# A change to a kernel

A Trainium2 kernel in raw Bass for eight cores. Each change is traced through the code before it is run; then its result is given, and at the end why.

## The inputs

From the reference program:

~~~python
kernel_name = 'mk_adj_resnorm_d1_adj_256_2a7fae'
_drawn_inputs = setup_inputs
def setup_inputs(seed: int = 0):
    np.random.seed(seed)
    _w = jnp.asarray
    def _rec_inputs():
        import jax
        import jax.numpy as jnp
        _gk = jax.random.key(seed)
        x = -0.0005207 + 1.001 * jax.random.normal(jax.random.fold_in(_gk, 1), (8, 2048, 256), jnp.float32)
        _w = (1.0 + jnp.arange(2048, dtype=jnp.float32)) ** -0.5
        _w = _w / _w.mean()
        _pij = jnp.clip(0.0078125 * _w[:, None] * _w[None, :], 0.0, 1.0)
        _a = jax.random.uniform(jax.random.fold_in(_gk, 2), (8, 2048, 2048)) < _pij
        adj = _a.astype(jnp.int32)
        return x, adj
    x, adj = _rec_inputs()
    def _L0_gnn_setup():
        import jax, jax.numpy as jnp
        import numpy as np
        B, N, D = (8, 1024, 256)
        H, HO = (4, 64)
        T = 5
        NEG = -1000000000.0
        EPS = 1e-06
        key = jax.random.key(seed)
        ks = jax.random.split(key, 6)
        nodes_embed = jax.random.normal(ks[0], (B, N, D), dtype=jnp.float32)
        node_adj = jax.random.randint(ks[1], (B, N, N), 0, T + 1)
        W = jax.random.normal(ks[2], (H, D, HO), dtype=jnp.float32) * (1.0 / np.sqrt(D))
        a_src = jax.random.normal(ks[3], (H, T, HO), dtype=jnp.float32) * 0.1
        a_dst = jax.random.normal(ks[4], (H, T, HO), dtype=jnp.float32) * 0.1
        bias = jnp.zeros((H, HO), dtype=jnp.float32)
        ln_gamma = jnp.ones((H, HO), dtype=jnp.float32)
        ln_beta = jnp.zeros((H, HO), dtype=jnp.float32)
        return {'nodes_embed': nodes_embed, 'node_adj': node_adj, 'W': W, 'a_src': a_src, 'a_dst': a_dst, 'bias': bias, 'ln_gamma': ln_gamma, 'ln_beta': ln_beta}
    _L0_gnn_all = _L0_gnn_setup()
    _L0_gnn_in = {k: v for k, v in _L0_gnn_all.items() if k in ('W', 'a_src', 'a_dst', 'bias', 'ln_gamma', 'ln_beta', )}
    del _L0_gnn_all
    return {
        "x": x,
        "adj": adj,
        "L0_gnn_W": _L0_gnn_in["W"],
        "L0_gnn_a_src": _L0_gnn_in["a_src"],
        "L0_gnn_a_dst": _L0_gnn_in["a_dst"],
        "L0_gnn_bias": _L0_gnn_in["bias"],
        "L0_gnn_ln_gamma": _L0_gnn_in["ln_gamma"],
        "L0_gnn_ln_beta": _L0_gnn_in["ln_beta"],
    }
def setup_inputs(seed=0):
    import zlib
    import numpy as np
    out = dict(_drawn_inputs(seed))
    spreads = {'L0_gnn_bias': (0.0, 0.1), 'L0_gnn_ln_gamma': (1.0, 0.2), 'L0_gnn_ln_beta': (0.0, 0.1)}
    factors = {}
    for name, (base, spread) in spreads.items():
        noise = np.random.default_rng([zlib.crc32(name.encode()), seed]).standard_normal(out[name].shape)
        drawn = base * np.exp(spread * noise) if base else spread * noise
        out[name] = jnp.asarray(drawn.astype(out[name].dtype))
    for name, factor in factors.items():
        out[name] = (out[name] * factor).astype(out[name].dtype)
    return out
~~~

## The kernel

This version passes the check below. Parts that the changes do not touch are left out, as marked.

~~~python
import numpy as np
from contextlib import ExitStack
import concourse.bass as bass
from concourse import mybir
F32 = mybir.dt.float32
F16 = mybir.dt.float16
BF16 = mybir.dt.bfloat16
F8 = mybir.dt.float8e4
U32 = mybir.dt.uint32
I32 = mybir.dt.int32
ALU = mybir.AluOpType
ACT = mybir.ActivationFunctionType
AX = mybir.AxisListType
CORES = 8
P = 128
EDGE4 = 0x38383838
NOT_EDGE4 = 0xC7C7C7C7
BIG = 2.0 ** 100
QUANTUM = 1.5 * 2.0 ** -40
SCALE = 4096.0
TINY = 2.0 ** -90
SLOPE = 0.01
EPS_HEAD = 1e-6
EPS_OUT = 1e-5
NEG = -1e9
SPAN_LIMIT = 11.0
LOW_LIMIT = 60.0
SIZE_LIMIT = 1e6
H_LIMIT = 15.9
HALVES = 2
WARM_BEATS = 80
ORDER = [(half, h) for half in range(2) for h in range(4)]
FEATURE_ORDER = list(range(8, 16)) + list(range(8))
OPERAND_ORDER = (0, 2, 1, 3)
MASK_SLOTS = 4
UNIT_STEPS = 28
OUT_STEPS = 4
FIRST_STORES = 16 * 4
class Steps:
    def __init__(self, sem):
        self.sem, self.base, self.n = sem, 0, 0
    def rebase(self, base):
        self.base, self.n = base, 0
    def chain(self, eng, ins):
        ins.then_inc(self.sem, 1)
        self.n += 1
        eng.wait_ge(self.sem, self.base + self.n)
def wait(eng, sem, value):
    if value > 0:
        eng.wait_ge(sem, value)
def adj_resnorm(nc, x, adj, x_cols, adj_cols, w, w_rows, w_cols, a_cols, a_src, a_dst, bias, gamma, beta, out):
    with nc.sbuf_tensor("flag", [1, 1], I32) as flag, nc.semaphore("y_out") as stored:
        fast_pass(nc, flag, stored, x, x_cols, adj_cols, w_rows, w_cols, a_cols, bias, gamma, beta, out)
        general_pass(nc, flag, stored, x, adj, w, a_src, a_dst, bias, gamma, beta, out)
def fast_pass(nc, flag, y_out, x, x_cols, adj_cols, w_rows, w_cols, a_cols, bias, gamma, beta, out):
    _, N, D = x.shape
    H, HO = gamma.shape
    KB = D // P
    TILES = N // P
    Q = TILES // 4
    HALF = N // HALVES
    HT = HALF // P
    UNITS = HALVES * H
    E1 = HO + 1
    SC = 2 * H
    WE = D + SC
    assert (N, D, H, HO) == (2048, 256, 4, 64) and TILES * SC == P
    TAIL = [(0, 4), (4, 4)]
    ctx = ExitStack()
    with ctx:
        def sb(name, shape, dt=F32):
            return ctx.enter_context(nc.sbuf_tensor(name, shape, dt))
        def sem(name):
            return ctx.enter_context(nc.semaphore(name))
        Mt = sb("Mt", [P, HALVES, Q, HALF, 4], F8)
        Gm = sb("Gm", [P, MASK_SLOTS, HALF, 4], F8)
        Lm = sb("Lm", [P, MASK_SLOTS, HALF, 4], F8)
        Us = sb("Us", [P, Q, HALF, 4], F8)
        Xh = [sb(f"Xh{i}", [P, TILES, 4 * E1], F16) for i in range(H)]
        sB = sb("sB", [P, H, HALF])
        hx = sb("hx", [P, TILES, H, E1])
        xT = sb("xT", [P, Q, KB, 512])
        xr = xT[:].rearrange("p q k i -> p (q k i)").rearrange("p (t d) -> p t d", d=D)
        low = sb("low", [P, HT, E1])
        Tt = sb("Tt", [P, TILES // 2, E1])
        We = sb("We", [P, KB, WE])
        wc = sb("wc", [P, H // 2, D])
        aa = sb("aa", [P, H // 2, 2])
        ac = sb("ac", [P, H // 2, 4])
        ones = sb("ones", [P, P], BF16)
        ident = sb("ident", [P, P])
        rowsS = sb("rowsS", [P, P])
        dd = sb("dd", [P, H, TILES])
        sm = sb("sm", [P, H, TILES])
        hf = sb("hf", [P, H, E1])
        hpart = sb("hpart", [P, H, E1], BF16)
        hs = sb("hs", [P, H, E1], BF16)
        gammaB = sb("gammaB", [P, D])
        betaB = sb("betaB", [P, D])
        biasB = sb("biasB", [P, D])
        sd = sb("sd", [P, H, 2, TILES])
        dpos = sb("dpos", [P, H, TILES])
        Bx = sb("Bx", [P, 2, H, TILES])
        rowf = sb("rowf", [P, H, TILES])
        pm = sb("pm", [P, 2 * SC])
        mx = sb("mx", [2 * SC, 1])
        mmb = sb("mmb", [P, 2 * SC])
        rd = sb("rd", [P, HT])
        st = sb("st", [P, HT, 6])
        mv1 = sb("mv1", [P, UNITS, HT, 2])
        rs1 = sb("rs1", [P, UNITS, HT])
        st2 = sb("st2", [P, HT, 12])
        mv = sb("mv", [P, HT, 2])
        mvt = sb("mvt", [P, HT, 2])
        mvh = sb("mvh", [P, HT, 2])
        rs2 = sb("rs2", [P, HT])
        rst = sb("rst", [P, HT])
        rsh = sb("rsh", [P, HT])
        nmr = sb("nmr", [P, 2, HT])
        epsH = sb("epsH", [P, 1])
        epsO = sb("epsO", [P, 1])
        primed = sb("primed", [P, 1])
        xpart = sb("xpart", [P, KB, Q])
        xtot = sb("xtot", [P, KB])
        place = sb("place", [P, 3])
        seen = sb("seen", [P, HALF], U32)
        viol = sb("viol", [P, 4])
        guard = sb("guard", [P, 16])
        acc = ctx.enter_context(nc.psum_tensor("acc", [P, 8, 512], F32))
        tiles = acc[:].rearrange("p b (t e) -> p (b t) e", t=2)
        SPREAD, MISC = 4, 6
        rows_d = nc.dram_tensor("score_rows", [P, P], F32).ap()
        w_in = sem("w_in")
        we_in = sem("we_in")
        a_in = sem("a_in")
        const_in = sem("const_in")
        x_in = [sem(f"x_in{j}") for j in range(Q)]
        adj_in = [sem(f"adj_in{m}") for m in range(HALVES * Q)]
        rows_out = sem("rows_out")
        sB_in = [sem(f"sB_in{n}") for n in range(UNITS)]
        xr_in = [sem(f"xr_in{i}") for i in range(HALVES)]
        made = sem("made")
# ... lines 143 to 159 left out
        mx_spread = sem("mx_spread")
        sd_turned = sem("sd_turned")
        rows_set = sem("rows_set")
        mean_full = sem("mean_full")
        hs_done = sem("hs_done")
        dd_done = sem("dd_done")
        exp_done = sem("exp_done")
        bx_done = sem("bx_done")
        x_prep0 = sem("x_prep0")
        x_prep = sem("x_prep")
        u_done = sem("u_done")
        gl_done = sem("gl_done")
        used = sem("used")
        acc_free = sem("acc_free")
        var1 = sem("var1")
        std1 = sem("std1")
        ln1 = sem("ln1")
        res = sem("res")
        var2 = sem("var2")
        std2 = sem("std2")
        varh = sem("varh")
        stdh = sem("stdh")
        vart = sem("vart")
        stdt = sem("stdt")
        nm_done = sem("nm_done")
        y_done = sem("y_done")
        y_last = sem("y_last")
        v_step = sem("v_step")
        p_step = sem("p_step")
        flag_in = sem("flag_in")
        flag_sum = sem("flag_sum")
        flag_set = sem("flag_set")
        def words(t, i, w):
            return t[:, i:i + w].rearrange("p w i c -> p (w i c)").bitcast(U32)
        def edge_words(m, w=1):
            return words(Mt[:, m // Q], m % Q, w)
        def rows_of(t):
            return t[0].rearrange("(t p) d -> p t d", p=P)
        block = ctx.enter_context(nc.Block())
        @block.sync
        def _(sp):
            sp.dma_start(aa[:], a_cols.rearrange("i e g s -> (i e) g s")).then_inc(a_in, 16)
            for j in range(2):
                sp.dma_start(xT[:, j], x_cols[j]).then_inc(x_in[j], 16)
            sp.dma_start(We[:, :, 0:D], w_rows).then_inc(we_in, 16)
            for j in range(2, Q):
                sp.dma_start(xT[:, j], x_cols[j]).then_inc(x_in[j], 16)
            for dst, src in ((biasB, bias), (gammaB, gamma), (betaB, beta)):
                sp.dma_start(dst[:], src.rearrange("(o h) e -> o (h e)", o=1).to_broadcast([P, D])).then_inc(const_in, 16)
            sp.wait_ge(rows_set, 1)
            sp.dma_start(rows_d, rowsS[:]).then_inc(rows_out, 16)
            sp.wait_ge(rows_out, 16)
            flat = rows_d.rearrange("(h s t) p -> h s (t p)", h=H, s=2)
            def load_scores(n):
                half, h = ORDER[n]
                if n >= H:
                    sp.wait_ge(u_done, 4 * (n - H) + 4)
                src = flat[h, 0:1, half * HALF:(half + 1) * HALF]
                sp.dma_start(sB[:, h, :], src.to_broadcast([P, HALF])).then_inc(sB_in[n], 16)
            for n in range(2, H):
                load_scores(n)
            sp.wait_ge(h_full, TILES)
            sp.wait_ge(sB_full, 4)
            sp.wait_ge(x_summed, Q)
            for half in range(HALVES):
                sp.wait_ge(adj_in[2 * half + 5], 16)
                sp.dma_start(xr[:, half * HT:(half + 1) * HT, :], rows_of(x)[:, half * HT:(half + 1) * HT, :]
                             ).then_inc(xr_in[half], 16)
            for n in range(H, UNITS):
                load_scores(n)
            def store(ready, value, t0, nt):
                sp.wait_ge(ready, value)
                sp.dma_start(rows_of(out)[:, t0:t0 + nt, :], xr[:, t0:t0 + nt, :]).then_inc(y_out, 16)
            store(y_done, 1, 0, HT)
            store(y_done, 2, HT, 4)
            store(y_last, 1, HT + 4, 2)
            store(y_last, 2, HT + 6, 2)
        @block.gpsimd
        def _(pool):
            ps = Steps(p_step)
            G = nc.gpsimd
            def chain(ins):
                ps.chain(pool, ins)
            chain(G.memset(ident[:], 0.0))
            G.affine_select(out=ident[:], in_=ident[:], compare_op=ALU.not_equal, fill=1.0,
                            base=0, pattern=[[-1, P]], channel_multiplier=1).then_inc(made, 1)
            pool.wait_ge(made, 1)
            def load_edges(m):
                pool.dma_start(Mt[:, m // Q, m % Q], adj_cols[m]).then_inc(adj_in[m], 16)
            def operands(h, j, t0, nt):
                ts = slice(t0, t0 + nt)
                t = Tt[:, 0:nt]
                hi, lo = Xh[h][:, ts, 2 * E1 * j:2 * E1 * j + E1], Xh[h][:, ts, 2 * E1 * j + E1:2 * E1 * (j + 1)]
                factors = Bx[:, j, h, ts].unsqueeze(2).to_broadcast([P, nt, E1])
                chain(G.tensor_tensor(t, hx[:, ts, h, :], factors, ALU.mult))
                chain(G.tensor_scalar(hi, t, 1.0, 0.0, ALU.mult, ALU.add))
                return G.tensor_tensor(lo, t, hi, ALU.subtract)
            def residual_in(half):
                pool.wait_ge(xr_in[half], 16)
                for t in range(half * HT, (half + 1) * HT, 2):
                    v = xr[:, t:t + 2, :]
                    chain(G.tensor_tensor(v, v, betaB[:].unsqueeze(1).to_broadcast([P, 2, D]), ALU.add))
            def head_apply(n):
                half, h = ORDER[n]
                shape = [P, HT, HO]
                pool.wait_ge(ln1, n + 1)
                v = hx[:, half * HT:(half + 1) * HT, h, 0:HO]
                y = xr[:, half * HT:(half + 1) * HT, h * HO:(h + 1) * HO]
                chain(G.tensor_tensor(v, v, mv1[:, n, :, 0:1].to_broadcast(shape), ALU.subtract))
                chain(G.tensor_tensor(v, v, rs1[:, n].unsqueeze(2).to_broadcast(shape), ALU.mult))
                chain(G.tensor_tensor(v, v, gammaB[:, h * HO:(h + 1) * HO].unsqueeze(1).to_broadcast(shape), ALU.mult))
                G.tensor_tensor(y, y, v, ALU.add).then_inc(res, 1)
            pool.wait_ge(x_in[2], 16)
            for m in range(4):
                load_edges(m)
            pool.wait_ge(bx_done, 1)
            for i, q in enumerate(OPERAND_ORDER):
                pool.wait_ge(h_out, FEATURE_ORDER.index(4 * q + 3) + 1)
                chain(operands(0, 0, 4 * q, 4))
                operands(0, 1, 4 * q, 4).then_inc(x_prep0, 1)
                pool.wait_ge(x_prep0, i + 1)
            for h in range(1, H):
                for g in range(2):
                    if h < 3:
                        load_edges(2 + 2 * h + g)
                    chain(operands(h, 0, 8 * g, 8))
                    operands(h, 1, 8 * g, 8).then_inc(x_prep, 1)
                    pool.wait_ge(x_prep, 2 * (h - 1) + g + 1)
            pool.wait_ge(const_in, 16 * 3)
            residual_in(0)
            for n in range(4):
                head_apply(n)
            residual_in(1)
            for n in range(4, UNITS - 1):
                head_apply(n)
        @block.scalar
        def _(act):
            act.dma_start(wc[:], w_cols).then_inc(w_in, 16)
            def sum_features(j):
                act.wait_ge(x_in[j], 16)
                junk = Gm[:, j].rearrange("p i c -> p (i c)").bitcast(F32).rearrange("p (k i) -> p k i", k=KB)
                for kb in range(KB):
                    last = nc.scalar.activation(junk[:, kb], xT[:, j, kb, :], ACT.Copy,
                                                accum_out=xpart[:, kb, j:j + 1])
                last.then_inc(x_summed, 1)
            def compare(n, q):
                h, k = ORDER[n][1], 4 * n + q
                if n == 0:
                    act.wait_ge(d_done, q + 1)
                if q == 0:
                    if n < 2:
                        act.wait_ge(sB_set, 2 * n + 2)
                    else:
                        act.wait_ge(sB_in[n], 16)
                wait(act, gl_done, k - 3)
                for c in range(4):
                    last = nc.scalar.activation(Us[:, q, :, c], sB[:, h, :], ACT.Relu,
                                                bias=dpos[:, h, 4 * q + c:4 * q + c + 1], scale=BIG, saturate=False)
                last.then_inc(u_done, 1)
            def deviation(src, dst, src_sem, dst_sem, value, eps):
                act.wait_ge(src_sem, value)
                nc.scalar.activation(dst, src, ACT.Sqrt, bias=eps[:, 0:1], scale=1.0).then_inc(dst_sem, 1)
            def head_deviation(n):
                deviation(mv1[:, n, :, 1], rs1[:, n], var1, std1, n + 1, epsH)
            def normalise(half, t0, nt, rs, value):
                act.wait_ge(nm_done, value)
                for t in range(t0, t0 + nt):
                    v = xr[:, half * HT + t, :]
                    last = nc.scalar.activation(v, v, ACT.Identity, bias=nmr[:, half, t:t + 1], scale=rs[:, t:t + 1])
                last.then_inc(y_done, 1)
            act.wait_ge(dset, 1)
            nc.scalar.activation(primed[:], epsH[:], ACT.Exp)
            for j in range(Q - 1):
                sum_features(j)
            for n in range(UNITS):
                for q in range(Q):
                    compare(n, q)
                    if (n, q) == (0, 0):
                        sum_features(Q - 1)
                    if (n, q) == (0, 2):
                        act.wait_ge(dd_done, 1)
                        for dst, src, scale in ((Bx[:, 0], dd[:], 1.0), (Bx[:, 1], dd[:], SLOPE), (rowf[:], sm[:], SLOPE - 1.0)):
                            nc.scalar.activation(dst, src, ACT.Exp, scale=scale).then_inc(exp_done, 1)
                    if 2 <= n < 7 and q == 3:
                        head_deviation(n - 2)
                    if (n, q) == (7, 2):
                        head_deviation(5)
                        deviation(mv[:, :, 1], rs2[:], var2, std2, 1, epsO)
            head_deviation(6)
            normalise(0, 0, HT, rs2, 1)
            for g, (t0, nt) in enumerate(TAIL):
                deviation(mvh[:, t0:t0 + nt, 1], rsh[:, t0:t0 + nt], varh, stdh, g + 1, epsH)
                deviation(mvt[:, t0:t0 + nt, 1], rst[:, t0:t0 + nt], vart, stdt, g + 1, epsO)
                if g == 0:
                    normalise(1, t0, nt, rst, 2)
        @block.tensor
        def _(pe):
            pe.wait_ge(ones_set, 1)
            for _ in range(WARM_BEATS):
                nc.tensor.matmul(acc[:, MISC + 1, 0:P], ones[:], ones[:], start=True, stop=True)
            pe.wait_ge(w_in, 16)
            pe.wait_ge(ac_set, 2)
            for kb in range(KB):
                for g in range(H // 2):
                    at = SC * kb + 4 * g
                    last = nc.tensor.matmul(acc[:, MISC, at:at + 4], wc[:, g, kb * P:(kb + 1) * P], ac[:, g, :],
                                            start=True, stop=True)
            last.then_inc(ws_full, 1)
            pe.wait_ge(ws_done, 1)
            def spread_scores(h, c):
                pe.wait_ge(x_in[c], 16)
                for kb in range(KB):
                    w = We[:, kb, D + 2 * h:D + 2 * h + 1].to_broadcast([P, P])
                    last = nc.tensor.matmul(acc[:, SPREAD + c, :], w, xT[:, c, kb, :], start=(kb == 0), stop=(kb == KB - 1))
                last.then_inc(sB_full, 1)
            def scores(q):
                pe.wait_ge(x_in[q], 16)
                for c in range(4):
                    for kb in range(KB):
                        last = nc.tensor.matmul(acc[:, MISC + q % 2, c * SC:(c + 1) * SC], xT[:, q, kb, c * P:(c + 1) * P],
                                                We[:, kb, D:WE], start=(kb == 0), stop=(kb == KB - 1))
                last.then_inc(s_full, 1)
            def project(i):
                t = FEATURE_ORDER[i]
                cols = WE if t >= HT else D
                wait(pe, h_out, i - 3)
                pe.wait_ge(x_in[t // 4], 16)
                for kb in range(KB):
                    last = nc.tensor.matmul(acc[:, i % 4, 0:cols], xT[:, t // 4, kb, t % 4 * P:(t % 4 + 1) * P],
                                            We[:, kb, 0:cols], start=(kb == 0), stop=(kb == KB - 1))
                last.then_inc(h_full, 1)
# ... lines 391 to 402 left out
            pe.wait_ge(mx_done, 1)
            nc.tensor.matmul(acc[:, MISC, 256:256 + 2 * SC], mx[:].to_broadcast([2 * SC, P]), ident[0:2 * SC, 0:2 * SC],
                             start=True, stop=True).then_inc(mx_spread, 1)
            project(10)
# ... lines 407 to 412 left out
            for kb in range(KB):
                last = nc.tensor.matmul(acc[:, MISC + 1, 0:D], xtot[:, kb:kb + 1].to_broadcast([P, P]), We[:, kb, 0:D],
                                        start=(kb == 0), stop=(kb == KB - 1))
            last.then_inc(mean_full, 1)
# ... lines 417 to 420 left out
            def sums(n, q):
                h, k = ORDER[n][1], 4 * n + q
                pe.wait_ge(gl_done, k + 1)
                if n == 0:
                    pe.wait_ge(x_prep0, max(OPERAND_ORDER.index(i) for i in range(q + 1)) + 1)
# ... lines 426 to 429 left out
                if q == 0:
                    wait(pe, acc_free, n - 1)
                for t in range(HT):
                    to = tiles[:, 8 * (n % 2) + t]
                    for c in range(4):
                        upper, lower = (m[:, k % MASK_SLOTS, t * P:(t + 1) * P, c] for m in (Gm, Lm))
                        v = Xh[h][:, 4 * q + c]
                        first = q == 0 and c == 0 and t % 2 == 0
                        nc.tensor.matmul(to[:, 0:E1], upper, v[:, 0:E1], start=first, stop=False, skip_group_check=True)
                        nc.tensor.matmul(to[:, 0:E1], upper, v[:, E1:2 * E1], start=False, stop=False, skip_group_check=True)
                        nc.tensor.matmul(to[:, E1:2 * E1], lower, v[:, 2 * E1:3 * E1], start=False, stop=False,
                                         skip_group_check=True)
                        last = nc.tensor.matmul(to[:, E1:2 * E1], lower, v[:, 3 * E1:4 * E1], start=False,
                                                stop=(q == Q - 1 and c == 3), skip_group_check=True)
                    if q == Q - 1:
                        last = nc.tensor.matmul(to[:, 0:E1], ones[:], hs[:, h, :], start=False, stop=True, skip_group_check=True)
                    if t % 4 == 3:
                        last.then_inc(used, 1)
            for n in range(UNITS):
                for q in range(Q):
                    sums(n, q)
            pe.wait_ge(flag_in, 1)
            pe.wait_ge(acc_free, UNITS - 1)
            nc.tensor.matmul(acc[0:1, 0, 0:1], guard[:, 0:1], guard[:, 1:2], start=True, stop=True).then_inc(flag_sum, 1)
        @block.vector
        def _(dve):
            vs = Steps(v_step)
            V = nc.vector
            def chain(ins):
                vs.chain(dve, ins)
            def take_scores(q):
                dve.wait_ge(s_full, q + 1)
                src = acc[:, MISC + q % 2, 0:4 * SC].rearrange("p (t h s) -> p h s t", t=4, h=H)
                V.tensor_scalar(sd[:, :, :, 4 * q:4 * q + 4], src, QUANTUM, QUANTUM, ALU.add, ALU.subtract).then_inc(s_out, 1)
                dve.wait_ge(s_out, q + 1)
                positions(q)
            def take_spread(h):
                for c in range(2):
                    dve.wait_ge(sB_full, 2 * h + c + 1)
                    V.tensor_scalar(sB[:, h, 512 * c:512 * (c + 1)], acc[:, SPREAD + c, :], QUANTUM, QUANTUM,
                                    ALU.add, ALU.subtract).then_inc(sB_set, 1)
            def positions(q):
                V.tensor_scalar(dpos[:, :, 4 * q:4 * q + 4], sd[:, :, 1, 4 * q:4 * q + 4], BIG, None, ALU.mult).then_inc(d_done, 1)
            def take_features(i):
                t = FEATURE_ORDER[i]
                dve.wait_ge(h_full, i + 1)
                last = V.tensor_copy(hx[:, t, :, 0:HO], acc[:, i % 4, 0:D].rearrange("p (h e) -> p h e", h=H))
                if t >= HT:
                    last = V.tensor_scalar(sd[:, :, :, t], acc[:, i % 4, D:WE].rearrange("p (h s) -> p h s", s=2), QUANTUM, QUANTUM,
                                           ALU.add, ALU.subtract)
                last.then_inc(h_out, 1)
            def masks(n, q, w=2):
                m, k = ORDER[n][0] * Q + q, 4 * n + q
                slot = k % MASK_SLOTS
                for i in range(w):
                    dve.wait_ge(adj_in[m + i], 16)
                wait(dve, used, 2 * (k + w - 1 - MASK_SLOTS) + 2)
                dve.wait_ge(u_done, k + w)
                u = words(Us, q, w)
                V.tensor_tensor(words(Gm, slot, w), u, edge_words(m, w), ALU.bitwise_and)
                V.scalar_tensor_tensor(words(Lm, slot, w), u, 0xFFFFFFFF, edge_words(m, w), ALU.bitwise_xor,
                                       ALU.bitwise_and).then_inc(gl_done, w)
            def look(m):
                chain(V.tensor_tensor(seen[:], edge_words(0) if m == 1 else seen[:], edge_words(m), ALU.bitwise_or))
            def evacuate(n, t0, nt):
                half, h = ORDER[n]
                a = tiles[:, 8 * (n % 2) + t0:8 * (n % 2) + t0 + nt]
                factors = rowf[:, h, half * HT + t0:half * HT + t0 + nt].unsqueeze(2).to_broadcast([P, nt, E1])
                w = low[:, t0:t0 + nt]
                dve.wait_ge(used, 8 * n + 6 + (t0 + nt) // 4)
                chain(V.tensor_tensor(w, a[:, :, E1:2 * E1], factors, ALU.mult))
                chain(V.tensor_tensor(a[:, :, 0:E1], a[:, :, 0:E1], w, ALU.add))
            def finish(n, t0, nt):
                half, h = ORDER[n]
                a = tiles[:, 8 * (n % 2) + t0:8 * (n % 2) + t0 + nt]
                v, r = a[:, :, 0:HO], rd[:, t0:t0 + nt]
                chain(V.reciprocal(r, a[:, :, HO]))
                chain(V.tensor_tensor(v, v, r.unsqueeze(2).to_broadcast([P, nt, HO]), ALU.mult))
                chain(V.tensor_tensor(v, v, biasB[:, h * HO:(h + 1) * HO].unsqueeze(1).to_broadcast([P, nt, HO]), ALU.add))
                dst = hx[:, half * HT + t0:half * HT + t0 + nt, h, 0:HO]
                last = V.scalar_tensor_tensor(dst, v, 0.0, dst, ALU.max, ALU.add)
                if n < UNITS - 1:
                    last.then_inc(acc_free, 1)
                    dve.wait_ge(acc_free, n + 1)
                else:
                    chain(last)
            def unit(n):
                evacuate(n, 0, HT)
                if n == 0:
                    dve.wait_ge(const_in, 16 * 3)
                finish(n, 0, HT)
            def head_stats(n):
                half, h = ORDER[n]
                for t in range(HT):
                    last = V.bn_stats(st[:, t, :], hx[:, half * HT + t, h, 0:HO])
                chain(last)
                for t in range(HT):
                    last = V.bn_aggr(mv1[:, n, t, :], st[:, t, :])
                last.then_inc(var1, 1)
            def head_factors(n):
                dve.wait_ge(std1, n + 1)
                V.reciprocal(rs1[:, n], rs1[:, n]).then_inc(ln1, 1)
            def out_stats(half, t0, nt, i, cols):
                for t in range(t0, t0 + nt):
                    last = V.bn_stats(st2[:, t, 6 * i:6 * i + 6], xr[:, half * HT + t, cols])
                chain(last)
            def out_variance(t0, nt, parts, m, var_sem, value):
                for t in range(t0, t0 + nt):
                    last = V.bn_aggr(m[:, t, :], st2[:, t, 0:6 * parts])
                last.then_inc(var_sem, 1)
                dve.wait_ge(var_sem, value)
            def out_factors(half, t0, nt, m, rs, std_sem, value):
                dve.wait_ge(std_sem, value)
                r = rs[:, t0:t0 + nt]
                chain(V.reciprocal(r, r))
                V.scalar_tensor_tensor(nmr[:, half, t0:t0 + nt], m[:, t0:t0 + nt, 0], -1.0, r, ALU.mult, ALU.mult
                                       ).then_inc(nm_done, 1)
            def largest(i, t0, nt):
                V.tensor_reduce(guard[:, 12 + i:13 + i], hx[:, t0:t0 + nt, :, 0:HO], AX.XYZ, ALU.max, apply_absolute_value=True)
            def mean_places():
                dve.wait_ge(made, 1)
                V.tensor_scalar(place[:, 0:1], ident[:, 1:2], ident[:, 2:3], -1.0, ALU.add, ALU.mult)
                V.tensor_scalar(place[:, 1:2], ident[:, 2:3], -1.0, None, ALU.mult)
                chain(V.tensor_tensor(place[:, 2:3], ident[:, 0:1], ident[:, 1:2], ALU.add))
                chain(V.tensor_tensor(place[:, 2:3], place[:, 2:3], ident[:, 2:3], ALU.add))
            def mean_first():
                dve.wait_ge(mean_full, 1)
                chain(V.tensor_scalar(hf[:, :, 0:HO], acc[:, MISC + 1, 0:D].rearrange("p (h e) -> p h e", h=H), TINY, None, ALU.mult))
                chain(V.tensor_copy(hpart[:], hf[:]))
            def mean_rest(i):
                chain(V.scalar_tensor_tensor(hf[:], hpart[:], place[:, i:i + 1], hf[:], ALU.mult, ALU.add))
                if i == 0:
                    chain(V.tensor_copy(hpart[:], hf[:]))
                else:
                    V.tensor_scalar(hs[:], hf[:], place[:, 2:3], None, ALU.mult).then_inc(hs_done, 1)
            def score_guard():
                V.tensor_tensor(guard[:, 4:8], mmb[:, 1:SC:2], mmb[:, SC + 1:2 * SC:2], ALU.add)
                chain(V.tensor_tensor(guard[:, 8:12], mmb[:, SC:2 * SC:2], mmb[:, 1:SC:2], ALU.subtract))
                V.tensor_reduce(viol[:, 3:4], guard[:, 12:15], AX.X, ALU.max)
                V.tensor_reduce(viol[:, 0:1], guard[:, 4:8], AX.X, ALU.max)
                V.tensor_reduce(viol[:, 1:2], guard[:, 8:12], AX.X, ALU.max)
                chain(V.tensor_reduce(viol[:, 2:3], mmb[:], AX.X, ALU.max))
                for i, limit in enumerate((SPAN_LIMIT, LOW_LIMIT, SIZE_LIMIT, H_LIMIT)):
                    last = V.tensor_scalar(viol[:, i:i + 1], viol[:, i:i + 1], limit, None, ALU.is_gt)
                chain(last)
            def edge_guard():
                chain(V.tensor_scalar(seen[:], seen[:], NOT_EDGE4, None, ALU.bitwise_and))
                chain(V.tensor_reduce(guard[:, 3:4], seen[:], AX.X, ALU.max))
                chain(V.tensor_scalar(guard[:, 3:4], guard[:, 3:4], 0.0, None, ALU.is_gt))
                chain(V.tensor_reduce(guard[:, 0:1], viol[:], AX.X, ALU.max))
                V.tensor_tensor(guard[:, 0:1], guard[:, 0:1], guard[:, 3:4], ALU.max).then_inc(flag_in, 1)
# ... lines 581 to 600 left out
                take_features(i)
            dve.wait_ge(h_out, 4)
            positions(2)
            dve.wait_ge(x_summed, Q)
            V.tensor_reduce(xtot[:], xpart[:], AX.X, ALU.add).then_inc(xtot_done, 1)
            dve.wait_ge(xtot_done, 1)
            take_features(4)
            take_features(5)
            masks(0, 0, 1)
            take_features(6)
            take_features(7)
            dve.wait_ge(h_out, 8)
            positions(3)
            view = sd[:].rearrange("p h s t -> p (h s) t")
            V.tensor_reduce(pm[:, 0:SC], view, AX.X, ALU.max)
            V.tensor_reduce(pm[:, SC:2 * SC], view, AX.X, ALU.min, negate=True).then_inc(pm_done, 1)
            take_features(8)
            dve.wait_ge(pm_turned, 1)
            V.tensor_reduce(mx[:], acc[0:2 * SC, MISC, 0:P], AX.X, ALU.max).then_inc(mx_done, 1)
            dve.wait_ge(sd_turned, 1)
            V.tensor_copy(rowsS[:], acc[:, MISC + 1, 0:P]).then_inc(rows_set, 1)
            take_features(9)
            dve.wait_ge(mx_spread, 1)
            chain(V.tensor_copy(mmb[:], acc[:, MISC, 256:256 + 2 * SC]))
            top = mmb[:, 1:SC:2].unsqueeze(2).to_broadcast([P, H, TILES])
            V.tensor_tensor(dd[:], sd[:, :, 1, :], top, ALU.subtract)
            V.tensor_tensor(sm[:], sd[:, :, 0, :], top, ALU.add).then_inc(dd_done, 1)
            take_features(10)
            dve.wait_ge(exp_done, 2)
            V.tensor_scalar(Bx[:], Bx[:], SCALE, None, ALU.mult).then_inc(bx_done, 1)
            take_features(11)
            masks(0, 1, 1)
            take_spread(1)
            take_features(12)
            mean_first()
            take_features(13)
            mean_rest(0)
            take_features(14)
            mean_rest(1)
            take_features(15)
            masks(0, 2, 1)
            masks(0, 3, 1)
            dve.wait_ge(h_out, TILES)
            largest(0, 0, 4)
            largest(1, 4, 4)
            largest(2, HT, HT)
            dve.wait_ge(exp_done, 3)
            for n in range(1, UNITS):
                if n >= 3:
                    head_factors(n - 3)
                masks(n, 0)
                if n == 1:
                    look(1)
                if n == 2:
                    score_guard()
                if n == 3:
                    look(2)
                if n == 4:
                    look(4)
                if n == 5:
                    look(6)
                if n == 7:
                    head_factors(5)
                    unit(6)
                    head_stats(6)
                masks(n, 2)
                if n < 7:
                    unit(n - 1)
                    head_stats(n - 1)
                if n == 3:
                    look(3)
                if n == 4:
                    look(5)
                if n == 5:
                    look(7)
                    edge_guard()
                if n == 6:
                    dve.wait_ge(res, 4)
                    out_stats(0, 0, HT, 0, slice(0, D))
                    out_variance(0, HT, 1, mv, var2, 1)
            head_factors(6)
            n, h = UNITS - 1, H - 1
            out_factors(0, 0, HT, mv, rs2, std2, 1)
            dve.wait_ge(res, 7)
            out_stats(1, 0, HT, 0, slice(0, h * HO))
            g_last = gammaB[:, h * HO:(h + 1) * HO]
            for g, (t0, nt) in enumerate(TAIL):
                ts = range(t0, t0 + nt)
                evacuate(n, t0, nt)
                finish(n, t0, nt)
                for t in ts:
                    last = V.bn_stats(st[:, t, :], hx[:, HT + t, h, 0:HO])
                chain(last)
                for t in ts:
                    last = V.bn_aggr(mvh[:, t, :], st[:, t, :])
                last.then_inc(varh, 1)
                dve.wait_ge(varh, g + 1)
                for t in ts:
                    v = hx[:, HT + t, h, 0:HO]
                    last = V.scalar_tensor_tensor(v, v, mvh[:, t, 0:1], g_last, ALU.subtract, ALU.mult)
                chain(last)
                dve.wait_ge(stdh, g + 1)
                chain(V.reciprocal(rsh[:, t0:t0 + nt], rsh[:, t0:t0 + nt]))
                for t in ts:
                    y = xr[:, HT + t, h * HO:(h + 1) * HO]
                    last = V.scalar_tensor_tensor(y, hx[:, HT + t, h, 0:HO], rsh[:, t:t + 1], y, ALU.mult, ALU.add)
                chain(last)
                out_stats(1, t0, nt, 1, slice(h * HO, D))
                out_variance(t0, nt, 2, mvt, vart, g + 1)
                out_factors(1, t0, nt, mvt, rst, stdt, g + 1)
            dve.wait_ge(nm_done, 1 + len(TAIL))
            for t in ts:
                v = xr[:, HT + t, :]
                last = V.tensor_scalar(v, v, rst[:, t:t + 1], nmr[:, 1, t:t + 1], ALU.mult, ALU.add)
                if t % 2 == 1:
                    last.then_inc(y_last, 1)
            dve.wait_ge(flag_sum, 1)
            V.tensor_copy(flag[:], acc[0:1, 0, 0:1]).then_inc(flag_set, 1)
def general_pass(nc, flag, stored, x, adj, w, a_src, a_dst, bias, gamma, beta, out):
    NB, N, D = x.shape
    H, _, HO = w.shape
    TY = a_src.shape[1]
    KB = D // P
    TILES = N // P
    ES = 2 * TY
    SC = H * ES
    ctx = ExitStack()
    with ctx:
        def sb(name, shape, dt=F32):
            return ctx.enter_context(nc.sbuf_tensor("g_" + name, shape, dt))
        def psum(name, shape):
            return ctx.enter_context(nc.psum_tensor("g_" + name, shape, F32))
        def sem(name):
            return ctx.enter_context(nc.semaphore("g_" + name))
# ... lines 735 to 769 left out
        rows_d = nc.dram_tensor("all_score_rows", [SC, N], F32).ap()
        const_in, x_in, adj_in, ed_in, xr_in = (sem(n) for n in ("const_in", "x_in", "adj_in", "ed_in", "xr_in"))
        rows_out, y_out = sem("rows_out"), sem("y_out")
        made = sem("made")
# ... lines 774 to 793 left out
        def settled(eng):
            eng.sem_inc(settled_at, 1)
        def tile_of(t, b, r):
            return t[b, r * P:(r + 1) * P]
        def units(b, unit):
            for h in range(H):
                for r in range(TILES):
                    unit(b * (H * TILES) + (r + h * TILES), h, r)
        block = ctx.enter_context(nc.Block())
        @block.sync
        def _(sp):
            with sp.If(sp.value_load(flag[0:1, 0:1]) != 0):
# ... lines 806 to 809 left out
                for h in range(H):
                    for s, a in enumerate((a_src, a_dst)):
                        at = h * ES + s * TY
                        sp.dma_start(aa[at:at + TY, :], a[h]).then_inc(const_in, 16)
                for dst, src in ((gammaB, gamma), (betaB, beta), (biasB, bias)):
                    sp.dma_start(dst[:], src.rearrange("(o h) e -> o (h e)", o=1).to_broadcast([P, D])
                                 ).then_inc(const_in, 16)
                sp.sem_inc(rows_free, 1)
                for b in range(NB):
# ... lines 819 to 827 left out
                    for h in range(H):
                        sp.wait_ge(w_done, b * (H * TILES) + (h * TILES + 1))
                        src = rows_d[h * ES + TY:(h + 1) * ES].rearrange("(o t) n -> o (t n)", o=1)
                        sp.dma_start(dB[:].rearrange("p t n -> p (t n)"), src.to_broadcast([P, TY * N])).then_inc(ed_in, 16)
                        for r in range(TILES):
                            sp.wait_ge(adj_taken, b * (H * TILES) + (r + h * TILES) + 1)
                            settled(sp)
                            sp.dma_start(adjI[:], tile_of(adj, b, r)).then_inc(adj_in, 16)
                    for r in range(TILES):
                        v = b * TILES + r
# ... lines 838 to 858 left out
                def rstd(index, src_sem, dst_sem):
                    pool.wait_ge(src_sem, index + 1)
                    nc.gpsimd.tensor_tensor(rs[:], vv[:], mhalf[:], ALU.pow).then_inc(dst_sem, 1)
# ... lines 862 to 866 left out
        @block.scalar
        def _(act):
            with act.If(act.value_load(flag[0:1, 0:1]) != 0):
                act.wait_ge(stored, FIRST_STORES)
                def unit(u, h, r):
                    act.wait_ge(w_done, u + 2)
                    nc.scalar.activation(prob[:], wt[:], ACT.Exp, bias=nmax[:, 0:1], scale=1.0,
                                         accum_out=den[:, 0:1]).then_inc(p_done, 1)
                    act.wait_ge(pt_full, u + 1)
                    nc.scalar.copy(probT[:], tr[:].rearrange("p b i -> p (b i)")).then_inc(pt_out, 1)
                for b in range(NB):
                    units(b, unit)
            act.nop()
        @block.tensor
        def _(pe):
# ... lines 882 to 914 left out
                def unit(u, h, r):
                    pe.wait_ge(p_done, u + 1)
                    for t in range(TILES):
                        last = nc.tensor.transpose(tr[:, t // 4, t % 4 * P:(t % 4 + 1) * P], prob[:, t * P:(t + 1) * P], ident[:])
                    last.then_inc(pt_full, 1)
                    pe.wait_ge(pt_out, u + 1)
                    for t in range(TILES):
                        last = nc.tensor.matmul(ao[:, 0:HO], probT[:, t * P:(t + 1) * P], hx[:, t, h, :],
                                                start=(t == 0), stop=(t == TILES - 1))
                    last.then_inc(o_full, 1)
# ... lines 925 to 931 left out
        def _(dve):
            V = nc.vector
            with dve.If(dve.value_load(flag[0:1, 0:1]) != 0):
# ... lines 935 to 942 left out
                def norm(s, t, width, eps, index, var_sem, rs_sem):
                    s.chain(dve, V.bn_stats(st[:], t[:]))
                    settled(dve)
                    s.chain(dve, V.bn_aggr(mv[:], st[:]))
                    V.tensor_scalar(vv[:], mv[:, 1:2], eps, None, ALU.add).then_inc(var_sem, 1)
                    dve.wait_ge(rs_sem, index + 1)
                    s.chain(dve, V.tensor_scalar(t[:], t[:], mv[:, 0:1], rs[:, 0:1], ALU.subtract, ALU.mult))
                def unit(s, u, h, r):
                    dve.wait_ge(adj_in, (u + 1) * 16)
                    V.tensor_copy(adjF[:], adjI[:]).then_inc(adj_taken, 1)
                    s.chain(dve, V.tensor_copy(es[:], sc[:, bass.ds(r, 1), h * ES:h * ES + TY].rearrange("p o t -> p (o t)")))
                    dve.wait_ge(adj_taken, u + 2)
                    for t in range(TY):
                        to = wt if t == 0 else part
                        s.chain(dve, V.tensor_scalar(part[:], dB[:, t, :], es[:, t:t + 1], None, ALU.add))
                        s.chain(dve, V.scalar_tensor_tensor(to[:], adjF[:], t + 1.0, part[:], ALU.is_equal, ALU.mult))
                        if t:
                            s.chain(dve, V.tensor_tensor(wt[:], wt[:], part[:], ALU.add))
                    s.chain(dve, V.scalar_tensor_tensor(wt[:], wt[:], SLOPE, wt[:], ALU.mult, ALU.max))
                    s.chain(dve, V.tensor_scalar(part[:], adjF[:], 0.0, NEG, ALU.is_equal, ALU.mult))
                    s.chain(dve, V.tensor_tensor(wt[:], wt[:], part[:], ALU.add))
                    V.tensor_reduce(nmax[:], wt[:], AX.X, ALU.max, negate=True).then_inc(w_done, 1)
                    dve.wait_ge(o_full, u + 1)
                    s.chain(dve, V.reciprocal(den[:], den[:]))
                    s.chain(dve, V.tensor_scalar(o[:], ao[:, 0:HO], den[:, 0:1], None, ALU.mult))
                    s.chain(dve, V.tensor_tensor(o[:], o[:], biasB[:, h * HO:(h + 1) * HO], ALU.add))
                    s.chain(dve, V.tensor_scalar(o[:], o[:], 0.0, None, ALU.max))
                    own = hx[:, bass.ds(r, 1), h, :].rearrange("p o e -> p (o e)")
                    s.chain(dve, V.tensor_tensor(o[:], o[:], own, ALU.add))
                    norm(s, o, HO, EPS_HEAD, u, var_done, rs_done)
                    s.chain(dve, V.tensor_tensor(o[:], o[:], gammaB[:, h * HO:(h + 1) * HO], ALU.mult))
                    dst = ho[:, bass.ds(r, 1), h * HO:(h + 1) * HO].rearrange("p o e -> p (o e)")
                    s.chain(dve, V.tensor_tensor(dst, o[:], betaB[:, h * HO:(h + 1) * HO], ALU.add))
                    assert s.n == UNIT_STEPS, s.n
# ... lines 977 to 1008 left out
def build_program(nc, shapes):
    args = [nc.dram_tensor(name, shape, dt, kind="ExternalInput").ap() for name, (shape, dt) in shapes.items()]
    out = nc.dram_tensor("out", shapes["x"][0], F32, kind="ExternalOutput").ap()
    adj_resnorm(nc, *args, out)
def kernel(x, adj, L0_gnn_W, L0_gnn_a_src, L0_gnn_a_dst, L0_gnn_bias, L0_gnn_ln_gamma, L0_gnn_ln_beta):
# ... lines 1014 to 1016 left out
    _, N, D = x.shape
    H, _, HO = w.shape
    KB, HALF = D // P, N // HALVES
    Q = N // (4 * P)
    x_cols = x.reshape(CORES, Q, 512, KB, P).transpose(0, 1, 4, 3, 2)
    adj_cols = adj.reshape(CORES, HALVES, HALF, Q, 4, P).transpose(0, 1, 3, 5, 2, 4).reshape(CORES, HALVES * Q, P, HALF, 4)
    whole = {"w": w, "w_rows": w.reshape(H, KB, P, HO).transpose(2, 1, 0, 3).reshape(P, KB, D),
             "w_cols": w.reshape(H // 2, 2, D, HO).transpose(1, 3, 0, 2).reshape(P, H // 2, D),
# ... lines 1025 to 1036 left out
~~~

## The check

Each version is built for the chip and then run in the instruction-level simulator with its race detector on. The run must end, and the outputs must be finite and agree with the reference within bounds. A version can fail by a data race, a semaphore race, a deadlock, NaN or inf, wrong values, a read of memory that it has not written, or a refusal by the build. The simulator fills memory that was never written with NaN and refuses most reads of bytes that still belong to an earlier tile. The race detector takes semaphore waits and drains, with what follows from them, as order. Queue order serves between TensorE's matmuls and transposes, except in the row-tile case below; on another engine it does not order a compute instruction's write after an earlier compute instruction's read, whatever the distance. It also counts as data races, when nothing orders them, two engines on one PSUM bank and 32-partition quadrant, reads included; two matmuls from different row tiles of one tiling mode into one bank and quadrant; and two Pool instructions in which different Q7 cores both read or both write the same 16 partitions, the cores being counted from each operand's start partition. A wait on an engine's compute instruction covers its earlier compute instructions. Most reads of SBUF or PSUM bytes last written under another tensor's name are refused, padding included.

## Change 1, to the kernel above

~~~diff
--- before.py
+++ after.py
@@ -32,7 +32,9 @@
 ORDER = [(half, h) for half in range(2) for h in range(4)]
 FEATURE_ORDER = list(range(8, 16)) + list(range(8))
 OPERAND_ORDER = (0, 2, 1, 3)
-MASK_SLOTS = 4
+MASK_SLOTS = 6
+U_SLOTS = 4
+SCORE_ROWS = 3
 UNIT_STEPS = 28
 OUT_STEPS = 4
 FIRST_STORES = 16 * 4
@@ -75,9 +77,9 @@
         Mt = sb("Mt", [P, HALVES, Q, HALF, 4], F8)
         Gm = sb("Gm", [P, MASK_SLOTS, HALF, 4], F8)
         Lm = sb("Lm", [P, MASK_SLOTS, HALF, 4], F8)
-        Us = sb("Us", [P, Q, HALF, 4], F8)
+        Us = sb("Us", [P, U_SLOTS, HALF, 4], F8)
         Xh = [sb(f"Xh{i}", [P, TILES, 4 * E1], F16) for i in range(H)]
-        sB = sb("sB", [P, H, HALF])
+        sB = sb("sB", [P, SCORE_ROWS, HALF])
         hx = sb("hx", [P, TILES, H, E1])
         xT = sb("xT", [P, Q, KB, 512])
         xr = xT[:].rearrange("p q k i -> p (q k i)").rearrange("p (t d) -> p t d", d=D)
@@ -212,12 +214,12 @@
             flat = rows_d.rearrange("(h s t) p -> h s (t p)", h=H, s=2)
             def load_scores(n):
                 half, h = ORDER[n]
-                if n >= H:
-                    sp.wait_ge(u_done, 4 * (n - H) + 4)
+                if n >= SCORE_ROWS:
+                    sp.wait_ge(u_done, 4 * (n - SCORE_ROWS) + 4)
                 src = flat[h, 0:1, half * HALF:(half + 1) * HALF]
-                sp.dma_start(sB[:, h, :], src.to_broadcast([P, HALF])).then_inc(sB_in[n], 16)
-            for n in range(2, H):
-                load_scores(n)
+                sp.dma_start(sB[:, n % SCORE_ROWS, :], src.to_broadcast([P, HALF])).then_inc(sB_in[n], 16)
+            load_scores(2)
+            load_scores(3)
             sp.wait_ge(h_full, TILES)
             sp.wait_ge(sB_full, 4)
             sp.wait_ge(x_summed, Q)
@@ -225,7 +227,8 @@
                 sp.wait_ge(adj_in[2 * half + 5], 16)
                 sp.dma_start(xr[:, half * HT:(half + 1) * HT, :], rows_of(x)[:, half * HT:(half + 1) * HT, :]
                              ).then_inc(xr_in[half], 16)
-            for n in range(H, UNITS):
+                load_scores(4 + half)
+            for n in range(6, UNITS):
                 load_scores(n)
             def store(ready, value, t0, nt):
                 sp.wait_ge(ready, value)
@@ -311,9 +314,9 @@
                         act.wait_ge(sB_set, 2 * n + 2)
                     else:
                         act.wait_ge(sB_in[n], 16)
-                wait(act, gl_done, k - 3)
+                wait(act, gl_done, k + 1 - U_SLOTS)
                 for c in range(4):
-                    last = nc.scalar.activation(Us[:, q, :, c], sB[:, h, :], ACT.Relu,
+                    last = nc.scalar.activation(Us[:, q, :, c], sB[:, n % SCORE_ROWS, :], ACT.Relu,
                                                 bias=dpos[:, h, 4 * q + c:4 * q + c + 1], scale=BIG, saturate=False)
                 last.then_inc(u_done, 1)
             def deviation(src, dst, src_sem, dst_sem, value, eps):
@@ -653,11 +656,10 @@
                     look(1)
                 if n == 2:
                     score_guard()
+                    look(2)
                 if n == 3:
-                    look(2)
+                    look(4)
                 if n == 4:
-                    look(4)
-                if n == 5:
                     look(6)
                 if n == 7:
                     head_factors(5)
@@ -667,11 +669,11 @@
                 if n < 7:
                     unit(n - 1)
                     head_stats(n - 1)
+                if n == 2:
+                    look(3)
                 if n == 3:
-                    look(3)
+                    look(5)
                 if n == 4:
-                    look(5)
-                if n == 5:
                     look(7)
                     edge_guard()
                 if n == 6:
~~~

### Trace

1. Hunks in the diff's order.
- Constants: `MASK_SLOTS` goes 4 to 6; `U_SLOTS = 4` and `SCORE_ROWS = 3` are new.
- Buffers: `Gm` and `Lm` grow to six slots, `Us` takes `U_SLOTS` slots, `sB` shrinks from four rows to three.
- `load_scores`: row `n % SCORE_ROWS`; the wait becomes `u_done >= 4 * (n - 3) + 4` for n >= 3; loads 2 and 3 go early.
- SP: `load_scores(4 + half)` sits in the xr loop; loads 6 and 7 follow it.
- `compare`: waits `gl_done >= k + 1 - U_SLOTS`, reads `sB[:, n % SCORE_ROWS, :]`.
- DVE loop: `look(2)`, `look(3)` move to n = 2; `look(4)`, `look(5)` to n = 3; `look(6)`, `look(7)` and `edge_guard()` to n = 4.

2. Space. Is there room for two more slots in each mask? One slot is 1024 * 4 = 4096 bytes per partition. `Gm` and `Lm` gain 16384 together and `sB` loses 4096, so the growth is 12288.
- Large tensors: Mt 32768, Gm and Lm 24576 each, Us 16384, four Xh 33280, sB 12288, hx 16640, xT 16384, in total 176896.
- low and Tt 4160, We 2112, wc 2048, seen 4096, in total 12416.
- The remaining small tensors come to about 10.5 KB.

The sum is near 199.9 KB against about 208 KiB (212992 bytes) usable, which is what the Trainium skill's SBUF page leaves after the descriptor scratch. It fits with about 13 KB to spare.

3. Mask slots. `masks` writes `words(Gm, slot, w)` with `slot = k % 6`. The first four calls have w = 1 and slots 0 to 3. Calls with w = 2 have even k: k = 4 gives slots 4, 5; k = 6 gives 0, 1; k = 30 gives 0, 1. No pair runs past slot 5.

The wait is `used >= 2 * (k + w - 1 - 6) + 2`. For k = 6 that is 4, so sums 0 and 1 are finished, and these read slots 0 and 1. For k = 30 it is 52, so sums through 25 are finished, and slots 0 and 1 belonged to 24 and 25. PE reads `k % MASK_SLOTS` after `gl_done >= k + 1`. The slots are safe.

4. The junk of `sum_features` lies in `Gm[:, j]`, j = 0 to 3, each 4096 bytes, still inside the tensor. DVE waits `x_summed, Q` before `masks(0, 0, 1)`. That closes it.

5. `Us`. The slot is still q. At k = 4 ACT waits `gl_done >= 1`, so the masks of k = 0 have read slot 0; at k = 31 it waits 28, which covers k = 27. The value equals the former `k - 3`.

6. Score rows. Does any load overwrite a row still being read?
- Rows 0 and 1 are first written by `take_spread`; ACT waits `sB_set` 2 and 4.
- Load 2 fills untouched row 2.
- Load 3 goes to row 0 after `u_done >= 4`, past unit 0's four compares.
- Load 4 goes to row 1 after 8, load 5 to row 2 after 12, load 6 to row 0 after 16, load 7 to row 1 after 20.

Each value covers the unit that last read the row, and those reads followed the earlier writes. Compares for n >= 2 wait on their own `sB_in[n]`. The rows hold.

7. Can SP block itself for ever?
- Load 3 needs `u_done` 4. `compare(0, 3)` needs `d_done` 4 from `positions(3)`, plus the exps after `dd_done`; the printed DVE lines for these follow `rows_set` and need nothing later from SP.
- Load 4 needs `u_done` 8, which needs `gl_done` up to 4, given by the masks of unit 0.
- xr half 1 needs `adj_in[7]`. Pool issues that DMA at h = 2, before its first `xr_in` wait.
- Load 5 needs `u_done` 12. That needs `gl_done` 8, so `masks(1, 2)`, which needs `used` 4 from PE. `head_deviation(0)` comes only after `compare(2, 3)` has incremented.

No cycle shows in the printed lines.

8. Moved reads of `Mt`. `look(m)` does `V.tensor_tensor(seen[:], ..., edge_words(m), ALU.bitwise_or)` with no wait of its own on `adj_in[m]`. It relies on a `masks` call having waited.
- `look(2)` at n = 2 and `look(3)` after it: `masks(0, 2, 1)` and `masks(0, 3, 1)` waited `adj_in[2]` and `adj_in[3]`. Ordered.
- `look(4)` at n = 3 sits after `masks(3, 0)`. `ORDER[3]` is (0, 3), so m = 0 and that call waits `adj_in[0]` and `adj_in[1]`. DVE's first wait on `adj_in[4]` is in `masks(4, 0)`, one trip later. In the older placement at n = 4 that call came just before the look.

9. Is `look(4)` ordered through another engine? The producer is `load_edges(4)`, a DMA from Pool at h = 1, into `Mt[:, 1, 0]`.
- Pool's later instructions follow the issue only. The Trainium skill's DMA page makes the completion semaphore the sign that data has landed, so `x_prep` proves nothing about it.
- SP waits `adj_in[5]`, not `adj_in[4]`, before xr half 0 and load 4. Load 4 feeds only unit 4.
- At n = 3 DVE has waited `u_done >= 14`, which reaches ACT's unit 3 compares and `sB_in[3]`. Load 3 is issued before SP's first adjacency wait.
- `used >= 16` reaches PE through unit 1 and Pool's operand steps, all ahead of `pool.wait_ge(xr_in[half], 16)`. `std1` goes back to DVE itself through ACT.

None of the printed waits that reach DVE before `look(4)` covers `adj_in[4]`.

10. Could an omitted line cover it? The omitted DVE lines come before `bx_done`, while Pool issues `load_edges(4)` only after `bx_done`; a DVE wait there would block for ever. Some PE lines are left out, but the PE code visible takes its masks through `gl_done` and nothing printed ties it to adjacency DMAs.

11. The other moved looks. `look(5)` at n = 3 follows `masks(3, 2)`, which waits `adj_in[2]`, `adj_in[3]` and `u_done` 16; load 4, the first link to SP's `adj_in[5]` wait, would show only at `u_done` 17. It is unordered too. `look(6)` at n = 4 comes after `masks(4, 0)` (`adj_in[4]`, `adj_in[5]`) but before `masks(4, 2)`, so it lacks `adj_in[6]`. `look(7)` follows `masks(4, 2)`, which waits `adj_in[6]` and `adj_in[7]`, and is safe. `edge_guard()` follows all looks, and `viol` was chained at n = 2.

12. Weighing. Slots, rows, space and SP's order hold. Three reads of `Mt` by DVE have no order against the DMA writes. The bytes probably land well before n = 3, so values would likely be right, but a detector that takes only waits and drains as order should report the DMA write of `Mt[:, 1, 0]` against `look(4)` on every schedule. The forecast is a data race, met first at `look(4)`.

Verdict before the run: it fails with a data race (chance of passing: 5 in 100).

### Result

The version failed with a data race.

~~~text
RaceCondition: Single-core race (core 0)
READ(Mt) without proper synchronization with prior op WRITE(Mt) that updates adj_in4 to 16, but this READ only waited on adj_in4 >= 0. The prior op is SDMA packets on SWDGE queue 0 (qPoolDynamic) engines 0,1,2,3,4,5,6,7,8,9,10,11,12,13,14,15 (#4 on engine 0).
Prior Instruction I-156 :  PL DMACopy wait:S[x_prep0]>=4 out=[dt.float8e4@Mt_set+16384:[[32768, 128], [1, 4096]]] in=[dt.int32@adj_cols_set+2097152:[[4096, 128], [1, 4096]]] queue=qPoolDynamic mode=Copy oob_is_err=True cce_op=AluOpType.bypass single_packet=False ant_dge_precooked=False  update:S[adj_in4]+=16
Current Instruction I-5183 : DVE TensorTensor out=[dt.uint32@seen_set:[[1024, 128], [1, 1024]]] in=[dt.uint32@seen_set:[[1024, 128], [1, 1024]], dt.uint32@Mt_set+4096:[[8192, 128], [1, 1024]]] op=AluOpType.bitwise_or  update:S[v_step]++1
~~~

## Trying a fix

Steps 8 and 9 found this: I-5183 is `look(4)`, whose uint32 offset 4096 is I-156's byte 16384, with `adj_in4` never awaited. A repair needs DVE's completion wait before each look; placed inside `look`, it also mends the looks at 5 and 6 from step 11.

~~~diff
--- before.py
+++ after.py
@@ -494,4 +494,5 @@
                                        ALU.bitwise_and).then_inc(gl_done, w)
             def look(m):
+                dve.wait_ge(adj_in[m], 16)
                 chain(V.tensor_tensor(seen[:], edge_words(0) if m == 1 else seen[:], edge_words(m), ALU.bitwise_or))
             def evacuate(n, t0, nt):
~~~

Each `look(m)` now follows the full completion of the DMA that filled its words, so looks 4, 5 and 6 are ordered. The new waits could deadlock only if Pool needed later DVE work before loads 4 to 7; it needs only features and `Bx`, finished before the DVE unit loop. No count or buffer changes. A hidden fault in the six slots or three score rows remains possible, but their arithmetic holds. Chance of passing: 93 in 100.

The patched version passed the check.

The run confirms that the completion wait inside `look` cures the race at `look(4)`; `look(5)` and `look(6)` were not tested alone, and the patched version was not run on a chip. "never awaited" is too strong: `masks(4, 0)` awaits `adj_in[4]`, but after that read. The waits at looks 1, 2, 3 and 7 repeat earlier ones. So a wait before every look is more than the repair needs: waits before only looks 4, 5 and 6 would serve too.

## Why change 1 failed

The deciding rule is in the Trainium skill's DMA page: the completion semaphore is the ordering available, and only the full 16 shows that all data has landed. Before the change, `masks(4, 0)` gave that wait just ahead of `look(4)`.

On a chip the guard could read old bytes if the load were late, so its edge check could be wrong. The load probably lands earlier, but nothing in the code guarantees it (not run).

The trace in hindsight. The forecast was right, by the reported cause. Steps 8 and 9, which decide the case, hold.

One detail of step 7 is false and changes nothing. Step 7 says that the printed DVE lines for `d_done` 4 and for the exps follow `rows_set`; `positions(3)` stands before `rows_set`, and only the lines for `dd_done` follow it. Neither needs a later step of SP, so the check for a deadlock holds.

The remaining small tensors in step 2 are an estimate; the build raised no space error. Step 10 and the cycle check in step 7 rest partly on omitted lines. The result settles that no omitted line orders `look(4)`. Step 11's races at `look(5)` and `look(6)` were not reported, since the message names one race, at `look(4)`; the patched version puts the same wait before both. Its pass also bears out the slots, score rows and order of SP from steps 3 to 7 in the simulator.

To carry over. When a read without its own wait is moved earlier in a software pipeline, list which earlier call waited on that DMA's semaphore and check that this call, or another wait that follows the DMA's full count, still precedes the read for the same index. If none does, give the read its own wait.
